# A change to a kernel

A Trainium2 kernel in raw Bass. Each change is traced through the code before it is run; then its result is given, and at the end why.

## The inputs

From the reference program:

~~~python
kernel_name = 'mk_prb_d1_jaxref_r8_866db7'
~~~

The reference program's inputs, by name, type and shape:

~~~text
L0_attn_x: float32 [8, 512, 128]
L0_attn_w_qkv: float32 [128, 3072]
L0_attn_w_out: float32 [1024, 128]
L0_attn_b_out: float32 [128]
L0_attn_logit_scale: float32 [16, 1, 1]
L0_ffn_Wqkv: float32 [6, 128, 3072]
L0_ffn_q_scale: float32 [6, 64]
L0_ffn_k_scale: float32 [6, 64]
L0_ffn_Wo: float32 [6, 1024, 128]
L0_ffn_ln_g: float32 [6, 128]
L0_ffn_ln_b: float32 [6, 128]
L0_ffn_W1: float32 [6, 128, 682]
L0_ffn_b1: float32 [6, 682]
L0_ffn_W2: float32 [6, 341, 128]
L0_ffn_b2: float32 [6, 128]
~~~

## The kernel

This version passes the check below. Parts that the changes do not touch are left out, as marked.

~~~python
from contextlib import ExitStack
import numpy as np
import concourse.bass as bass
from concourse import mybir
P = 128
ALU = mybir.AluOpType
ACT = mybir.ActivationFunctionType
F32 = mybir.dt.float32
I32 = mybir.dt.int32
BF16 = mybir.dt.bfloat16
X = mybir.AxisListType.X
DIM = 128
H, DH = 16, 64
PAIRS = H // 2
INNER = H * DH
WIN = 32
KEYS = 2 * WIN
CST = 3 * 128 + KEYS
SEQ = 512
NU = SEQ // P
NW = P // WIN
QK_SCALE = 8.0
MAX_LOG_SCALE = float(np.log(1.0 / 0.01))
NORM_FLOOR = 1e-24
EPS = 1e-5
FH = int(DIM * 4 * 2 / 3)
CH = [P, P, FH - 2 * P]
NC = len(CH)
ONES_ROW = 96
NEG = -1e30
ROOT_CONSTS = (3.0, 12.0, 768.0)
ROOT_SCALE = 8192.0
RS = 11
RS_POOL = 12
STEPS = PAIRS * NU
NB_ = 8
FOLD = {(0, 3): 0, (1, 0): 1, (1, 2): 2, (1, 3): 3}
class Turn:
    def __init__(self, l, b, c, v, first=False, last=False):
        self.l, self.b, self.c, self.v, self.first, self.last = l, b, c, v, first, last
        self.static = isinstance(b, int)
        self.t = l * (NB_ * NU) + b * NU + c
        self.f1, self.f2 = l * NB_ + b - 1, l * NB_ + b - 2
        self.ahead = v if not self.static or b < NB_ - 1 else 1 - v
    def has(self, k):
        if not self.static:
            return True
        n = self.b * NU + self.c + k
        return (not self.first or n >= 0) and (not self.last or n < NB_ * NU)
    def ffn(self, d):
        if not self.static:
            return True
        return (not self.first or self.b >= d) and (not self.last or self.b - d < NB_)
    def first_batch(self):
        return self.static and self.b == 0
    def finishes(self):
        return self.last and not (self.static and self.b < 2)
    def turn_of(self, b, c):
        return self.static and self.b == b and self.c == c
    def batch(self, d):
        return (self.b + d) % NB_ if self.static else self.b + d
def build(nc, x_in, consts, a_logit, a_bout, a_wqk, a_wv, a_wo, l_wqk, l_wv, l_wo, l_scale, l_w1, l_w2, l_small, out, xd, accd, vd):
    NB = x_in.shape[0]
    L = l_w1.shape[0]
    NBLK = NB * NU
# ... lines 66 to 68 left out
    with ExitStack() as ctx:
        def sb(name, shape, dt=F32):
            return ctx.enter_context(nc.sbuf_tensor(name, shape, dt))
        credits = {}
        def sem(name, credit=0):
            s = ctx.enter_context(nc.semaphore(name))
            credits[name] = (s, credit)
            return s
        def at(name, n):
            return n + credits[name][1]
        x = sb("x", [P, NBLK * DIM])
        acc = sb("acc", [P, NBLK * DIM])
        xnT = sb("xnT", [P, SEQ])
        xs = sb("xs", [P, NU, DIM])
        xT = sb("xT", [P, 2, DIM])
        zero = sb("zero", [WIN, DIM])
        edge = sb("edge", [1, 1])
        xw = sb("xw", [P, NU, DIM])
        qk = sb("qk", [P, 2 * INNER])
        sq = sb("sq", [P, 2 * INNER])
        t12 = sb("t12", [P, 4 * INNER])
        qn = sb("qn", [P, 2 * INNER])
        qT = sb("qT", [P, PAIRS, P])
        kpad = sb("kpad", [P, H, WIN + SEQ])
        es = sb("es", [P, INNER])
        pn = sb("pn", [P, INNER])
        pT = sb("pT", [P, 2, H, WIN])
        y = sb("y", [P, H, P])
        wm = sb("wm", [P, 4 * INNER])
        wv = sb("wv", [P, PAIRS, DIM])
        wo = sb("wo", [P, PAIRS, DIM])
        cst = sb("cst", [P, CST])
        tab = sb("tab", [P, 2, NU, 2, DH])
        tabl = sb("tabl", [P, 2, NU, 2, DH])
        qks = sb("qks", [P, 2, DH])
        mask = sb("mask", [P, H // 2, KEYS], BF16)
        msel = sb("msel", [P, 2, P], BF16)
        ss = sb("ss", [P, 2 * H])
        c15 = sb("c15", [P, 2 * H])
        root_const = sb("root_const", [P, len(ROOT_CONSTS), 2 * H])
        floor_const = sb("floor_const", [P, 2 * H])
        rn = sb("rn", [P, 2 * H])
        rt = sb("rt", [P, 2 * H])
        mx = sb("mx", [P, H])
        den = sb("den", [P, H])
        rden = sb("rden", [P, H])
        sc = sb("sc", [P, H])
        boutb = sb("boutb", [P, DIM])
        st = sb("st", [P, NU, 6])
        agg = sb("agg", [P, NU, 2])
        gap = sb("gap", [P, NU])
        ass = sb("ass", [P, NU * 4])
        arn = sb("arn", [P, NU * 4])
        art = sb("art", [P, NU * 4])
        amx = sb("amx", [P, NU, 2])
        aden = sb("aden", [P, 2, NU, 2])
        ardn = sb("ardn", [P, 2, NU, 2])
        fhalf = sb("fhalf", [P, NU])
        frn = sb("frn", [P, NU])
        frt = sb("frt", [P, NU])
        xsh = sb("xsh", [P, NU, DIM])
        w1 = sb("w1", [P, 2 * FH])
        w1s = sb("w1s", [P, 2 * FH])
        w2 = sb("w2", [P, NC, DIM])
# ... lines 133 to 140 left out
        wqkA = wqkL[0].rearrange("p (a c) -> p a c", a=PAIRS)
        wv0, wo0 = sq[:, INNER:2 * INNER], fh[:, 0:2].rearrange("p c n -> p (c n)")
        eA = t12[:].rearrange("p (j s k) -> p j s k", j=NU, s=2)
        pTA = kpad[:].rearrange("p h c -> p (h c)")[:, 0:4 * NU * SEQ].rearrange("p (v s k q) -> p v s k q", v=2, s=2, k=SEQ // WIN)
        qkA = qn[:].rearrange("p (v u c) -> p v u c", v=2, u=NU)
        qTA, kTA = (qk[:].rearrange("p (i v c) -> p i v c", i=2, v=2)[:, i] for i in range(2))
        wvA, woA = (w[:].rearrange("p a d -> p (a d)") for w in (wv, wo))
        sqA = sq[:, 0:INNER]
        vA = qT[:].rearrange("p (v k) d -> p v k d", v=2)
        ones = pT[:].rearrange("p n h q -> p (n h q)")[:, SEQ:2 * SEQ]
# ... lines 151 to 154 left out
        xnn = pn[:, 0:SEQ]
        fnt = xnT[:]
        fg = qk[:, 0:SEQ]
        fxn = qk[:, 3 * SEQ:4 * SEQ]
        ps = ctx.enter_context(nc.psum_tensor("ps", [P, 8 * 512], F32))
        def bank(n, w=1):
            return ps[:, 512 * n:512 * (n + w)]
# ... lines 162 to 179 left out
        s_wqs = sem("s_wqs")
        s_avg = sem("s_avg")
        s_mask = sem("s_mask")
        s_row = sem("s_row")
# ... lines 184 to 187 left out
        s_tab = sem("s_tab")
        l_fl = sem("l_fl")
        l_gs = sem("l_gs")
        l_rs = sem("l_rs")
        a_st = sem("a_st")
        a_mv = sem("a_mv")
# ... lines 194 to 238 left out
        l_sqk = sem("l_sqk")
        l_ss = sem("l_ss")
        l_rq = sem("l_rq")
        l_rk = sem("l_rk")
        l_rotq = sem("l_rotq")
        l_rotk = sem("l_rotk")
        l_qn = sem("l_qn")
        l_tq = sem("l_tq")
        l_tk = sem("l_tk")
        l_qT = sem("l_qT")
        l_kT = sem("l_kT")
        l_s = sem("l_s")
        l_mx = sem("l_mx")
        l_sub = sem("l_sub")
        l_e = sem("l_e")
        l_den = sem("l_den")
        l_rd = sem("l_rd")
        l_p = sem("l_p")
        l_pT = sem("l_pT")
        l_y = sem("l_y")
        l_y0sb = sem("l_y0sb")
        l_y1sb = sem("l_y1sb")
        l_o = sem("l_o")
        l_x = sem("l_x")
        f_w = sem("f_w")
        f_b = sem("f_b")
        f_bs = sem("f_bs")
        f_zero = sem("f_zero")
        f_ld = sem("f_ld")
        f_st = sem("f_st")
        f_mv = sem("f_mv")
        f_hv = sem("f_hv")
        f_gs = sem("f_gs")
        f_rs = sem("f_rs")
        f_dv = sem("f_dv")
        f_xn = sem("f_xn")
        f_xt = sem("f_xt")
        f_T = sem("f_T")
        f_u = sem("f_u")
        f_g = sem("f_g")
        f_h = sem("f_h")
        f_o = sem("f_o")
        f_x = sem("f_x")
        s_fin = sem("s_fin")
        s_out = sem("s_out")
        def keys(odd, u):
            rows = slice(odd * DH, (odd + 1) * DH)
            return (kpad[rows].rearrange("p (a s) c -> p a s c", s=2)[:, :, odd, WIN + u * P:WIN + (u + 1) * P],
                    pool2[rows].rearrange("p (h c) -> p h c", h=PAIRS))
        def layers(eng, turn):
            def layer(l, v, first=False, last=False):
                for b in range(-1 if first else 0, 2):
                    for c in range(NU):
                        turn(Turn(l, b, c, v, first, last))
                with eng.Fori(2, NB - 1) as b:
                    for c in range(NU):
                        turn(Turn(l, b, c, v, first, last))
                for b in range(NB - 1, NB + 2 if last else NB):
                    for c in range(NU):
                        turn(Turn(l, b, c, v, first, last))
            layer(0, 0, first=True)
            with eng.Fori(0, L // 2 - 1) as pair:
                layer(pair * 2 + 1, 1)
                layer(pair * 2 + 2, 0)
            layer(L - 1, 1, last=True)
        def periods(b, first, last):
            for a in range(-2 if first else 0, PAIRS + 2 if last else PAIRS):
                yield a, b * PAIRS + a, lambda d, a=a: (not first or a + d >= 0) and (not last or a + d < PAIRS)
        def all_batches(eng, attend):
            attend(0, True, False)
            with eng.Fori(1, NB - 1) as b:
                attend(b, False, False)
            attend(NB - 1, False, True)
        def past(eng, s, n):
            if not (isinstance(n, int) and n <= 0):
                eng.wait_ge(s, n)
        def fold_part(s):
            if s.static and not s.last and (s.b, s.c) in FOLD:
                return s.l + 1, 1 - s.v, FOLD[s.b, s.c]
            return None
        def slot(h):
            return h % 2 * PAIRS + h // 2
        def heads(ap, n):
            return ap.rearrange("p (h d) -> p h d", h=n)
        def newton(pool, done, count, root, half, tmp, steps=range(RS_POOL), scaled=False):
            for step in steps:
                const = root_const[:, step // 4] if scaled else c15[:, 0:root.shape[-1]]
                to, a, b, op = ((tmp, root, root, ALU.mult), (tmp, tmp, half, ALU.mult),
                                (tmp, const, tmp, ALU.subtract), (root, root, tmp, ALU.mult))[step % 4]
                if step:
                    pool.wait_ge(done, count * RS_POOL + step)
                nc.gpsimd.tensor_tensor(to, a, b, op).then_inc(done, 1)
        block = ctx.enter_context(nc.Block())
        @block.sync
        def _(sp):
# ... lines 334 to 336 left out
            def load_tokens(b, done):
                sp.dma_start(acc[:, b * SEQ:(b + 1) * SEQ].rearrange("p (k d) -> p k d", k=NU),
                             x_dram[:, b * NU:(b + 1) * NU, :]).then_inc(done, 16)
# ... lines 340 to 349 left out
            def layer_row(ap, l):
                return ap[bass.ds(l, 1)].rearrange("a p n -> (a p) n")
            def layer_projection(l, v):
                sp.dma_start(wqkL[v], layer_row(l_wqk, l)).then_inc(s_wq, 16)
            def layer_value_output(l):
                sp.dma_start(wv[:].rearrange("p h d -> p (h d)"), layer_row(l_wv, l)).then_inc(s_wvo, 16)
                sp.dma_start(wo[:].rearrange("p h d -> p (h d)"), layer_row(l_wo, l)).then_inc(s_wvo, 16)
            def layer_scales(l):
                sp.dma_start(qks[:].rearrange("p a d -> p (a d)"),
                             l_scale[bass.ds(l, 1)].rearrange("a n -> (a n)").partition_broadcast(P)).then_inc(s_wqs, 16)
            def layer_up(l):
                sp.dma_start(w1[:], layer_row(l_w1, l)).then_inc(s_w1, 16)
                sp.dma_start(sm[:], layer_row(l_small, l)).then_inc(s_w1, 16)
            def layer_down(l):
                sp.dma_start(w2[:].rearrange("p c d -> p (c d)"), layer_row(l_w2, l)).then_inc(s_w2, 16)
            def store_tokens(b):
                rows = x[:, bass.ds(b * SEQ, SEQ)].rearrange("p (k d) -> p k d", k=NU)
                to = xd[bass.ds(b, 1)].rearrange("a n d -> (a n) d")
                sp.dma_start(to[WIN:WIN + SEQ, 0:DH].rearrange("(k p) d -> p k d", p=P), rows[:, :, 0:DH]).then_inc(s_xd, 16)
                sp.dma_start(to[WIN + 1:WIN + SEQ + 1, DH:DIM].rearrange("(k p) d -> p k d", p=P),
                             rows[:, :, DH:DIM]).then_inc(s_xd, 16)
# ... lines 371 to 379 left out
            def store_sums(b):
                to, rows = accd[:, bass.ds(b * SEQ, SEQ)], acc[:, bass.ds(b * SEQ, SEQ)]
                sp.wait_ge(a_acc, (b + 1) * PAIRS)
                sp.dma_start(to, rows).then_inc(s_accd, 16)
# ... lines 384 to 408 left out
            def turn(s):
# ... lines 410 to 412 left out
                if s.has(4):
                    past(sp, l_y, t + 1)
                    rows = xd[bass.ds(s.batch(1), 1)].rearrange("a n d -> (a n) d")
                    sp.dma_start(xs[:, c], rows[WIN + c * P:WIN + (c + 1) * P]).then_inc(l_xs[c], 16)
                if c == 2 and s.ffn(2) and not s.finishes():
                    sp.wait_ge(s_xd, 32 * (2 * NB + s.f2 + 1))
                if s.has(3):
# ... lines 420 to 425 left out
                if s.turn_of(0, 3) and not s.last:
                    past(sp, l_pk, s.l * NBLK)
                    if s.first:
                        sp.wait_ge(s_accd, 16 * NB)
# ... lines 430 to 435 left out
                if s.turn_of(1, 2) and s.last:
                    sp.wait_ge(l_o, s.l * NBLK)
                    sp.dma_start(wm[:], accd[:]).then_inc(s_accr, 16)
                if s.turn_of(NB - 1, 0) and not s.last:
                    sp.wait_ge(f_bs, s.l + 1)
                    layer_up(s.l + 1)
                if c == 1 and s.ffn(2):
                    if s.finishes():
                        b = s.batch(-2)
                        sp.wait_ge(s_fin, b + 1)
                        sp.dma_start(out_dram[bass.ds(b, 1)].rearrange("b p k d -> p (b k) d"),
                                     x[:, bass.ds(b * SEQ, SEQ)].rearrange("p (k d) -> p k d", k=NU)).then_inc(s_out, 16)
                    else:
                        sp.wait_ge(f_x, s.f2 + 1)
                        store_tokens(s.batch(-2))
                if c == 3 and s.has(0):
                    b = s.batch(0)
                    rows = x[:, bass.ds(b * SEQ, SEQ)].rearrange("p (k d) -> p k d", k=NU)
                    sp.wait_ge(l_x, t + 1)
                    sp.dma_start(xsh[:, :, 0:DH], rows[:, :, 0:DH]).then_inc(f_ld, 16)
                    sp.dma_start(xsh[1:P, :, DH:DIM], rows[0:P - 1, :, DH:DIM]).then_inc(f_ld, 16)
                    sp.dma_start(xsh[0:1, 1:NU, DH:DIM], rows[P - 1:P, 0:NU - 1, DH:DIM]).then_inc(f_ld, 16)
            layers(sp, turn)
            sp.wait_ge(s_out, 16 * NB)
        @block.gpsimd
        def _(pool):
            nc.gpsimd.memset(zero[:], 0.0).then_inc(s_zero, 1)
            nc.gpsimd.memset(c15[:], 1.5).then_inc(s_avg, 1)
            for k, value in enumerate(ROOT_CONSTS):
                nc.gpsimd.memset(root_const[:, k], value).then_inc(s_avg, 1)
            nc.gpsimd.memset(floor_const[:], NORM_FLOOR).then_inc(s_avg, 1)
            nc.gpsimd.memset(ones, 1.0).then_inc(s_avg, 1)
            pool.wait_ge(s_avg, 3 + len(ROOT_CONSTS))
            def token_root(b):
                pool.wait_ge(a_xg, b + 1)
                newton(pool, a_xr, b, frn[:], fhalf[:], frt[:])
            def normalize_tokens(b):
                tokens = acc[:, bass.ds(b * SEQ, SEQ)]
                past(pool, a_xt, b)
                nc.gpsimd.tensor_tensor(heads(xnn, NU), heads(tokens, NU), agg[:, :, 0:1].to_broadcast([P, NU, DIM]),
                                        ALU.subtract).then_inc(a_dev, 1)
                pool.wait_ge(a_dev, b + 1)
                pool.wait_ge(a_xr, (b + 1) * RS_POOL)
                nc.gpsimd.tensor_tensor(heads(xnn, NU), heads(xnn, NU), frn[:].unsqueeze(2).to_broadcast([P, NU, DIM]),
                                        ALU.mult).then_inc(a_xn, 1)
                nc.gpsimd.tensor_tensor(heads(tokens, NU), heads(tokens, NU), boutb[:].unsqueeze(1).to_broadcast([P, NU, DIM]),
                                        ALU.add).then_inc(a_b, 1)
            def copy_batch(b):
                pool.wait_ge(a_xn, b + 1)
                nc.gpsimd.tensor_copy(x[:, bass.ds(b * SEQ, SEQ)], xnn).then_inc(a_xcp, 1)
            def attend(b, first, last):
                for a, i, has in periods(b, first, last):
                    if has(-1):
                        n = i - 1
                        pool.wait_ge(a_rd, n + 1)
                        past(pool, a_rb, n)
                        nc.gpsimd.tensor_tensor(heads(rdenA, NU * 2), heads(ones, NU * 2),
                                                ardn[:, (a - 1) % 2].rearrange("p u h -> p (u h)").unsqueeze(2)
                                                .to_broadcast([P, NU * 2, DH]), ALU.mult).then_inc(a_rx, 1)
                    if has(2):
                        n, v = i + 2, a % 2
# ... lines 497 to 499 left out
                        groups = qkA[:, v].rearrange("p u c -> p (u c)")
                        nc.gpsimd.tensor_tensor(sqA, groups, groups, ALU.mult).then_inc(a_sq, 1)
                        pool.wait_ge(a_gs, n + 1)
                        newton(pool, a_rs, n, arn[:], ass[:], art[:])
                        root = arn[:].rearrange("p (u c) -> p u c", u=NU)[:, :, 0:2]
                        pool.wait_ge(a_rs, (n + 1) * RS_POOL)
                        nc.gpsimd.tensor_tensor(root, root, sc[:, 2 * c:2 * c + 2].unsqueeze(1).to_broadcast([P, NU, 2]),
                                                ALU.mult).then_inc(a_sr, 1)
                        pool.wait_ge(a_sr, n + 1)
                        nc.gpsimd.tensor_tensor(heads(groups, NU * 4), heads(groups, NU * 4),
                                                arn[:].unsqueeze(2).to_broadcast([P, NU * 4, DH]), ALU.mult).then_inc(a_kn, 1)
                    if a == 3 and not last:
                        token_root(b + 1)
# ... lines 513 to 515 left out
                        copy_batch(b + 1)
            token_root(0)
            pool.wait_ge(s_ld, 16 * 3)
            normalize_tokens(0)
            copy_batch(0)
            all_batches(pool, attend)
            pool.wait_ge(a_acc, NB * PAIRS)
            nc.gpsimd.memset(kpad[:], 0.0).then_inc(s_zero, 1)
            def turn(s):
                c, t = s.c, s.t
                if s.has(1):
                    pool.wait_ge(l_rd, t + 2)
                    past(pool, l_pT, t + 1)
                    nc.gpsimd.tensor_tensor(heads(pn[:], H), heads(es[:], H),
                                            rden[:].unsqueeze(2).to_broadcast([P, H, KEYS]), ALU.mult).then_inc(l_p, 1)
                if s.has(3):
                    pool.wait_ge(l_rq, t + 4)
                    nc.gpsimd.tensor_tensor(t1[:, 0:INNER], t1[:, 0:INNER], t2[:, 0:INNER], ALU.add).then_inc(l_rotq, 1)
                    pool.wait_ge(l_rk, t + 4)
                    nc.gpsimd.tensor_tensor(t1[:, INNER:2 * INNER], t1[:, INNER:2 * INNER], t2[:, INNER:2 * INNER],
                                            ALU.add).then_inc(l_rotk, 1)
                    pool.wait_ge(l_gs, t + 4)
                    newton(pool, l_rs, t + 3, rn[:], ss[:], rt[:], scaled=True)
                if c == 1 and s.ffn(1):
                    n = s.f1
                    pool.wait_ge(f_gs, n + 1)
                    newton(pool, f_rs, n, frn[:], fhalf[:], frt[:])
                    past(pool, f_xt, n)
                    nc.gpsimd.tensor_tensor(heads(fnt, NU), xsh[:], agg[:, :, 0:1].to_broadcast([P, NU, DIM]),
                                            ALU.subtract).then_inc(f_dv, 1)
                    pool.wait_ge(f_dv, n + 1)
                    pool.wait_ge(f_rs, (n + 1) * RS_POOL)
                    nc.gpsimd.tensor_tensor(heads(fnt, NU), heads(fnt, NU), frn[:].unsqueeze(2).to_broadcast([P, NU, DIM]),
                                            ALU.mult).then_inc(f_xn, 1)
            layers(pool, turn)
        @block.scalar
        def _(act):
            act.wait_ge(s_ld, 16 * 3)
            act.activation(mask[:], cst[:, P:P + KEYS].unsqueeze(1).to_broadcast([P, H // 2, KEYS]),
                           ACT.Copy).then_inc(s_mask, 1)
            act.activation(msel[:].rearrange("p a q -> p (a q)"), cst[:, P + KEYS:CST], ACT.Copy).then_inc(s_mask, 1)
            act.wait_ge(s_sc, 1)
            act.activation(sc[:], sc[:], ACT.Exp).then_inc(s_sc, 1)
            act.wait_ge(s_sc, 2)
            act.activation(sc[:], sc[:], ACT.Copy, scale=-1.0).then_inc(s_sc, 1)
            def copy_tokens(b):
                act.wait_ge(a_xt, b + 1)
                act.activation(xnT[:], ps_w, ACT.Copy).then_inc(a_xtsb, 1)
            def exponentials(a, n, j):
                t = n * NU + j
                act.wait_ge(a_mx, t + 1)
                past(act, a_T, t - 3)
                for h in range(2):
                    e = act.activation(eA[:, j, h], bank(j % 2 * 2 + h), ACT.Exp, bias=amx[:, j, h:h + 1], scale=-1.0,
                                       accum_out=aden[:, a % 2, j, h:h + 1])
                e.then_inc(a_e, 1)
# ... lines 572 to 611 left out
            def copy_y(half, src):
                return act.activation(y[:].rearrange("p h (w q) -> p w h q", w=NW)[:, 2 * half:2 * half + 2],
                                      src.rearrange("p (w h q) -> p w h q", w=2, h=H), ACT.Copy)
            def gelu(n, c, layer):
                if c == 0:
                    act.wait_ge(f_bs, layer)
                act.wait_ge(f_u, n * NC + (c + 1))
                past(act, f_h, n * NC + c)
                act.activation(fg[0:CH[c], :], bank(7)[0:CH[c], :], ACT.Gelu,
                               bias=b1s[0:CH[c], NC + c:NC + c + 1]).then_inc(f_g, 1)
            def turn(s):
                c, t = s.c, s.t
                if s.has(3):
                    act.wait_ge(l_pq, t + 4)
                    past(act, l_ss, t + 3)
                    act.activation(sq[:, 0:INNER], pool3, ACT.Square).then_inc(l_sqq, 1)
                if s.has(2):
                    past(act, l_s, t + 2)
# ... lines 630 to 633 left out
                if s.has(3):
                    act.wait_ge(l_pk, t + 4)
                    act.activation(sq[:, INNER:2 * INNER], pool1, ACT.Square).then_inc(l_sqk, 1)
                if s.has(2):
                    if s.turn_of(-1, 2):
# ... lines 639 to 642 left out
                if c == 2 and s.ffn(1):
                    act.wait_ge(f_xt, s.f1 + 1)
                    act.activation(fxn, ps_x, ACT.Copy).then_inc(f_T, 1)
                part = fold_part(s)
# ... lines 647 to 670 left out
        def _(dve):
            def token_statistics(b, blocks):
                for u in blocks:
                    stat = nc.vector.bn_stats(st[:, u], acc[:, bass.ds(b * SEQ + u * P, P)])
                stat.then_inc(a_st, 1)
            def token_moments(b):
                dve.wait_ge(a_st, (b + 1) * 2)
                past(dve, a_dev, b)
                nc.vector.memset(gap[:], 0.0)
                for u in range(NU):
                    stat = nc.vector.bn_aggr(agg[:, u], st[:, u])
                stat.then_inc(a_mv, 1)
            def token_guess(b):
                dve.wait_ge(a_mv, b + 1)
                past(dve, a_xn, b)
                nc.vector.tensor_scalar(fhalf[:], agg[:, :, 1], EPS, 0.5, ALU.add, ALU.mult).then_inc(a_hv, 1)
                dve.wait_ge(a_hv, b + 1)
                nc.vector.tensor_scalar(frn[:].bitcast(I32), fhalf[:].bitcast(I32), -0.5, float(0x5F3759DF - (1 << 22)),
                                        ALU.mult, ALU.add).then_inc(a_xg, 1)
            def smallest(n, j):
                dve.wait_ge(a_s, n * NU + j + 1)
                nc.vector.tensor_reduce(amx[:, j], bank(j % 2 * 2, 2).rearrange("p (s k) -> p s k", s=2), X,
                                        ALU.min).then_inc(a_mx, 1)
            def transpose_weights(a, n, j):
                dve.wait_ge(a_e, n * NU + j + 1)
                if j == 0:
                    past(dve, a_y, n - 1)
                nc.vector.transpose(pTA[:, a % 2, :, :, j * WIN:(j + 1) * WIN],
                                    eA[:, j].rearrange("p s (k c) -> p s k c", c=WIN)).then_inc(a_T, 1)
            def attend(b, first, last):
                for a, i, has in periods(b, first, last):
                    if has(-2):
# ... lines 703 to 706 left out
                        nc.vector.tensor_tensor(oTA[:, a % 2].rearrange("p (j g q) -> p j g q", j=NU, g=NW),
                                                ps_heads[:, :, 0:P].rearrange("p g (j q) -> p j g q", j=NU),
                                                rB.rearrange("p (j g q) -> p j g q", j=NU, g=NW), ALU.mult).then_inc(a_ysb, 1)
                    if has(0):
                        smallest(i, 0)
# ... lines 712 to 723 left out
                    if has(-2):
# ... lines 725 to 727 left out
                        if (a - 2) % PAIRS == 0:
                            dve.wait_ge(a_b, b + 1)
                        else:
                            dve.wait_ge(a_acc, n)
                        nc.vector.tensor_tensor(tokens, tokens, ps_w, ALU.add).then_inc(a_acc, 1)
                    if has(2):
                        n = i + 2
                        dve.wait_ge(a_sq, n + 1)
                        past(dve, a_kn, n)
                        nc.vector.tensor_reduce(ass[:], heads(sqA, NU * 4), X, ALU.add).then_inc(a_ss, 1)
                        dve.wait_ge(a_ss, n + 1)
                        nc.vector.tensor_scalar(ass[:], ass[:], NORM_FLOOR, 0.5, ALU.max, ALU.mult).then_inc(a_fl, 1)
                        dve.wait_ge(a_fl, n + 1)
                        nc.vector.tensor_scalar(arn[:].bitcast(I32), ass[:].bitcast(I32), -0.5,
                                                float(0x5F3759DF - (1 << 22)), ALU.mult, ALU.add).then_inc(a_gs, 1)
                    if has(0):
                        smallest(i, 2)
# ... lines 745 to 762 left out
            def scale_tables(l):
                dve.wait_ge(s_wqs, (l + 1) * 16)
                nc.vector.tensor_tensor(tabl[:, 0].rearrange("p b c d -> p b (c d)"), tab[:, 0].rearrange("p b c d -> p b (c d)"),
                                        qks[:].rearrange("p c d -> p (c d)").unsqueeze(1).to_broadcast([P, NU, 2 * DH]),
                                        ALU.mult)
                for lo, hi in ((0, DH // 2), (DH // 2, 0)):
                    t = nc.vector.tensor_tensor(tabl[:, 1, :, :, lo:lo + DH // 2], tab[:, 1, :, :, lo:lo + DH // 2],
                                                qks[:, :, hi:hi + DH // 2].unsqueeze(1).to_broadcast([P, NU, 2, DH // 2]),
                                                ALU.mult)
                t.then_inc(s_tab, 1)
                dve.wait_ge(s_tab, l + 1)
            def rotate(i, u, src, done):
                half = slice(i * INNER, (i + 1) * INNER)
                q3, t13, t23 = heads(src, H), heads(t1[:, half], H), heads(t2[:, half], H)
                nc.vector.tensor_tensor(t13, q3, tabl[:, 0, u, i].unsqueeze(1).to_broadcast([P, H, DH]), ALU.mult)
                swapped = src.rearrange("p (h s d) -> p h s d", h=H, s=2)[:, :, ::-1, :]
                nc.vector.tensor_tensor(t23.rearrange("p h (s d) -> p h s d", s=2), swapped,
                                        tabl[:, 1, u, i].rearrange("p (s d) -> p s d", s=2).unsqueeze(1)
                                        .to_broadcast([P, H, 2, DH // 2]), ALU.mult).then_inc(done, 1)
            def statistics(n):
                dve.wait_ge(f_ld, (n + 1) * 48)
                for k in range(NU):
                    stat = nc.vector.bn_stats(st[:, k], xsh[:, k])
                stat.then_inc(f_st, 1)
                dve.wait_ge(f_st, n + 1)
                nc.vector.memset(gap[:], 0.0)
                for k in range(NU):
                    stat = nc.vector.bn_aggr(agg[:, k], st[:, k])
                stat.then_inc(f_mv, 1)
                dve.wait_ge(f_mv, n + 1)
                nc.vector.tensor_scalar(fhalf[:], agg[:, :, 1], EPS, 0.5, ALU.add, ALU.mult).then_inc(f_hv, 1)
                dve.wait_ge(f_hv, n + 1)
                nc.vector.tensor_scalar(frn[:].bitcast(I32), fhalf[:].bitcast(I32), -0.5, float(0x5F3759DF - (1 << 22)),
                                        ALU.mult, ALU.add).then_inc(f_gs, 1)
            def gate(n, c):
                dve.wait_ge(f_g, n * NC + (c + 1))
                if c == 0:
                    past(dve, f_o, n)
                nc.vector.scalar_tensor_tensor(out=fh[0:CH[c], c], in0=bank(6)[0:CH[c], :], scalar=b1s[0:CH[c], c:c + 1],
                                               in1=fg[0:CH[c], :], op0=ALU.add, op1=ALU.mult).then_inc(f_h, 1)
            def ffn_bias(l):
                dve.wait_ge(s_w1, (l + 1) * 32)
                past(dve, f_u, l * NB * NC)
                nc.vector.tensor_scalar(w1s[:], w1[:], sm[:, 0:1], None, ALU.mult).then_inc(f_w, 1)
                dve.wait_ge(f_b, l + 1)
                for half in range(2):
                    c0 = half * NC
                    nc.vector.tensor_tensor(b1s[:, c0:c0 + NC - 1], sm[:, 2 + c0:1 + c0 + NC], ps_x[:, c0:c0 + NC - 1], ALU.add)
                    last = nc.vector.tensor_tensor(b1s[0:CH[-1], c0 + NC - 1:c0 + NC], sm[0:CH[-1], 1 + c0 + NC:2 + c0 + NC],
                                                   ps_x[0:CH[-1], c0 + NC - 1:c0 + NC], ALU.add)
                last.then_inc(f_bs, 1)
                dve.wait_ge(f_bs, l + 1)
            def turn(s):
                c, t = s.c, s.t
                if s.has(1):
                    dve.wait_ge(l_e, t + 2)
                    nc.vector.tensor_reduce(den[:], heads(es[:], H), X, ALU.add).then_inc(l_den, 1)
                    dve.wait_ge(l_den, t + 2)
                    nc.vector.reciprocal(rden[:], den[:]).then_inc(l_rd, 1)
                if s.turn_of(NB - 1, 1) and not s.last:
                    scale_tables(s.l + 1)
                if s.has(3):
                    u = (c + 3) % NU
                    dve.wait_ge(l_sqq, t + 4)
                    past(dve, l_qn, t + 3)
                    rotate(0, u, pool3, l_rq)
                    dve.wait_ge(l_sqk, t + 4)
                    rotate(1, u, pool1, l_rk)
                    nc.vector.tensor_reduce(ss[:], heads(sq[:], 2 * H), X, ALU.add).then_inc(l_ss, 1)
                if s.has(0):
                    dve.wait_ge(l_o, t + 1)
                    xb = x[:, bass.ds((s.b * NU + c) * DIM, DIM)]
                    nc.vector.tensor_tensor(xb, xb, ps_o, ALU.add).then_inc(l_x, 1)
                if s.has(3):
                    dve.wait_ge(l_ss, t + 4)
                    nc.vector.tensor_tensor(ss[:], ss[:], floor_const[:], ALU.max).then_inc(l_fl, 1)
                    dve.wait_ge(l_fl, t + 4)
                    nc.vector.tensor_scalar(rn[:].bitcast(I32), ss[:].bitcast(I32), -0.5, float(0x5F3759DF),
                                            ALU.mult, ALU.add).then_inc(l_gs, 1)
                if c == 1 and s.ffn(1):
                    statistics(s.f1)
                if s.has(1):
                    dve.wait_ge(l_p, t + 2)
                    past(dve, l_y, t + 1)
                    nc.vector.transpose(pT[:].rearrange("p n h q -> p n h q"),
                                        pn[:].rearrange("p (h n k) -> p n h k", h=H, n=2)).then_inc(l_pT, 1)
                if c == 0 and s.ffn(2):
                    gate(s.f2, 2)
                if c == 1 and s.ffn(2):
                    n = s.f2
                    dve.wait_ge(f_o, n + 1)
                    xb = x[:, bass.ds(s.batch(-2) * SEQ, SEQ)]
                    nc.vector.tensor_tensor(xb, xb, bank(7), ALU.add).then_inc(f_x, 1)
                    if s.finishes():
                        dve.wait_ge(f_x, n + 1)
                        dve.wait_ge(s_accr, 16)
                        nc.vector.tensor_tensor(xb, xb, wm[:, bass.ds(s.batch(-2) * SEQ, SEQ)], ALU.add).then_inc(s_fin, 1)
                if s.turn_of(1, 1):
                    ffn_bias(s.l)
                if c >= 2 and s.ffn(1):
                    gate(s.f1, c - 2)
                if s.has(2):
                    dve.wait_ge(l_s, t + 3)
                    nc.vector.tensor_reduce(mx[:], heads(pool1, H), X, ALU.max).then_inc(l_mx, 1)
                    dve.wait_ge(l_mx, t + 3)
                    past(dve, l_p, t + 2)
                    nc.vector.tensor_tensor(heads(es[:], H), heads(pool1, H),
                                            mx[:].unsqueeze(2).to_broadcast([P, H, KEYS]), ALU.subtract).then_inc(l_sub, 1)
                if s.has(3):
                    dve.wait_ge(l_rs, (t + 4) * RS_POOL)
                    dve.wait_ge(l_rotq, t + 4)
                    dve.wait_ge(l_rotk, t + 4)
                    past(dve, l_tk, t + 3)
                    nc.vector.tensor_tensor(heads(qn[:], 2 * H), heads(t1, 2 * H),
                                            rn[:].unsqueeze(2).to_broadcast([P, 2 * H, DH]), ALU.mult).then_inc(l_qn, 1)
            dve.wait_ge(s_tb, 16)
            scale_tables(0)
            dve.wait_ge(s_avg, 3 + len(ROOT_CONSTS))
            layers(dve, turn)
        @block.tensor
        def _(pe):
            def products(q, a, b, to_bank):
                for h in range(H):
                    to = slot(h)
                    if to // 4 == q:
                        rows = slice(h % 2 * DH, (h % 2 + 1) * DH)
                        m = nc.tensor.matmul(to_bank[:, to % 4 * DIM:(to % 4 + 1) * DIM], a[rows, h // 2], b[rows, h // 2],
                                             start=True, stop=True)
                m.then_inc(s_m, 1)
            def fold(n, q):
                pe.wait_ge(s_wvo, n * 32)
                products(q, wv, wo, ps_x)
            def fold_first(q):
                pe.wait_ge(s_wv0, 32)
                pe.wait_ge(a_e, NB * STEPS - (q < 2))
                products(q, wv0.rearrange("p (h d) -> p h d", h=PAIRS), wo0.rearrange("p (h d) -> p h d", h=PAIRS), bank(q))
            def project(src, i, v, pool):
                for s in range(2):
                    m = nc.tensor.matmul(pool[:, s * 512:(s + 1) * 512], src,
                                         wqkL[v][:, i * INNER + s * 512:i * INNER + (s + 1) * 512], start=True, stop=True)
                return m
            def transposes(i, pool, src, half=None):
                for a in range(PAIRS) if half is None else range(half * 4, half * 4 + 4):
                    t = nc.tensor.transpose(pool[:, a * P:(a + 1) * P], src[:, i * INNER + a * P:i * INNER + (a + 1) * P], ident)
                return t
            pe.wait_ge(s_ld, 16 * 3)
            pe.wait_ge(s_wa, 48)
            def transpose_tokens(b):
                pe.wait_ge(a_xn, b + 1)
                for u in range(NU):
                    t = nc.tensor.transpose(ps_w[:, u * P:(u + 1) * P], xnn[:, u * P:(u + 1) * P], ident)
                t.then_inc(a_xt, 1)
            def scores(a, i, j):
                t = i * NU + j
                if j == 0:
                    pe.wait_ge(a_qT, i + 1)
                    pe.wait_ge(a_kT, i + 1)
                past(pe, a_e, t - 1)
                for h in range(2):
                    rows = slice(h * DH, (h + 1) * DH)
                    m = nc.tensor.matmul(bank(j % 2 * 2 + h), qTA[rows, a % 2, j * P:(j + 1) * P], kTA[rows, a % 2],
                                         start=True, stop=True)
                m.then_inc(a_s, 1)
            def values_times(v, part):
                for k in range(part * 8, part * 8 + 8):
                    for h in range(2):
                        cols = slice(h * DH, (h + 1) * DH)
                        for g in range(NW):
                            rows = slice(g * WIN, (g + 1) * WIN)
                            m = nc.tensor.matmul(ps_heads[cols, g, 0:P], vrep[v][rows, k, cols], pTA[rows, v, h, k],
                                                 start=(k == 0), stop=(k == SEQ // WIN - 1), skip_group_check=True)
                return m
            def has(n0, d):
                return n0 is None or 0 <= n0 + d < NB * PAIRS
            def project_pair(m2, e, c, n0=None):
                i = m2 * 2 + e
                if has(n0, 0):
                    scores(e, i, 0)
                if has(n0, 2):
# ... lines 942 to 948 left out
                    for u in range(NU):
                        m = nc.tensor.matmul((ps_q, ps_k)[u // 2][:, u % 2 * 256:(u % 2 + 1) * 256], xnT[:, u * P:(u + 1) * P],
                                             wqkL[0][:, bass.ds(c * 256, 256)], start=True, stop=True)
                        if u % 2 == 1:
                            m.then_inc(a_p, 1)
                    past(pe, a_vsb, n)
                    past(pe, a_rB, i - 1)
                    for u in range(NU):
                        m = nc.tensor.matmul(ps_v[:, u * P:(u + 1) * P], xnT[:, u * P:(u + 1) * P],
                                             wvA[:, bass.ds(c * DIM, DIM)], start=True, stop=True)
                    m.then_inc(a_v, 1)
                if has(n0, 0):
                    scores(e, i, 1)
            def attend_pair(m2, e, c, n0=None):
                i = m2 * 2 + e
                if has(n0, 1):
                    n = i + 1
                    pe.wait_ge(a_kn, n + 1)
                    for part, src, done in ((0, ps_q, a_tq), (1, ps_k, a_tk)):
                        if has(n0, 2):
                            pe.wait_ge(a_qk, (n + 1) * 2 + part + 1)
                        else:
                            past(pe, a_ysb, i - 1)
                        for u in range(NU):
# ... lines 973 to 1029 left out
            def windows_times(u, pools):
                for new in range(2):
                    for w in range(NW):
                        rows = slice(w * WIN, (w + 1) * WIN)
                        m = nc.tensor.matmul(pools[w // 2][:, w % 2 * 512:(w % 2 + 1) * 512], (xs if new else xw)[rows, u],
                                             pT[rows, new].rearrange("p h q -> p (h q)"), start=(new == 0), stop=(new == 1),
                                             skip_group_check=True)
                return m
            def ffn_transpose(n):
                pe.wait_ge(f_xn, n + 1)
                for k in range(NU):
                    t = nc.tensor.transpose(ps_x[:, k * P:(k + 1) * P], fnt[:, k * P:(k + 1) * P], ident)
                t.then_inc(f_xt, 1)
            def tokens_transposed(s):
                if s.has(2):
                    pe.wait_ge(l_qT, 2 * s.t + 6)
                pe.wait_ge(l_xT, s.t + 4 if s.has(4) else L * NBLK)
                ffn_transpose(s.f1)
            def ffn_up(n, c):
                pe.wait_ge(f_T, n + 1)
                past(pe, f_x, n)
                past(pe, f_h, n * NC + c)
                for half in range(2):
                    m = nc.tensor.matmul(bank(6 + half)[0:CH[c], :],
                                         w1s[:, half * FH + c * P:half * FH + c * P + CH[c]], fxn, start=True, stop=True)
                m.then_inc(f_u, 1)
            def ffn_down(n):
                pe.wait_ge(f_h, (n + 1) * NC)
                for k in range(NU):
                    for c in range(NC):
                        rows = P if c < NC - 1 else ONES_ROW + 1
                        m = nc.tensor.matmul(bank(7)[:, k * DIM:(k + 1) * DIM], fh[0:rows, c, k * P:(k + 1) * P],
                                             w2[0:rows, c], start=(c == 0), stop=(c == NC - 1))
                m.then_inc(f_o, 1)
            def ffn_bias(l):
                pe.wait_ge(s_w1, (l + 1) * 32)
                for half in range(2):
                    for c in range(NC):
                        col = half * NC + c
                        m = nc.tensor.matmul(ps_x[0:CH[c], col:col + 1],
                                             w1[:, half * FH + c * P:half * FH + c * P + CH[c]], sm[:, 1:2], start=True, stop=True)
                m.then_inc(f_b, 1)
            def turn(s):
                c, t = s.c, s.t
                part = fold_part(s)
                if s.has(2):
                    pe.wait_ge(l_qn, t + 3)
                    past(pe, l_y1sb, t + 1)
                    if s.has(3):
# ... lines 1079 to 1098 left out
                if part is not None:
                    n, v, q = part
                    if c == 2 and s.ffn(1):
                        pe.wait_ge(f_T, s.f1 + 1)
                    if s.has(2):
                        pe.wait_ge(l_qT, 2 * t + 6)
# ... lines 1105 to 1122 left out
                if s.has(4):
# ... lines 1124 to 1132 left out
                    if c == 2 and s.ffn(1):
                        pe.wait_ge(f_T, s.f1 + 1)
                    nc.tensor.transpose(ps_x[:, 0:P], xs[:, c], ident).then_inc(l_xt, 1)
                if s.has(2):
# ... lines 1137 to 1155 left out
                if s.has(1):
                    u = (c + 1) % NU
                    pe.wait_ge(l_pT, t + 2)
                    pe.wait_ge(l_xw[u], (s.l * NB + s.b + (2 if c == 3 else 1)) * 16)
                    past(pe, l_x, t + 1)
                    if s.has(2):
# ... lines 1162 to 1167 left out
                if s.has(4):
# ... lines 1169 to 1172 left out
                    if c >= 2 and s.ffn(1):
                        pe.wait_ge(f_h, s.f1 * NC + (c - 1))
                    pe.wait_ge(l_xT, t + 5)
                    if s.turn_of(NB - 1, 0):
# ... lines 1177 to 1186 left out
                    project(xT[:, c % 2], 1, s.ahead, pool1).then_inc(l_pk, 1)
            pe.wait_ge(s_avg, 1)
            pe.wait_ge(s_mask, 2)
            pe.wait_ge(s_row, 2)
# ... lines 1191 to 1215 left out
def pairs_of_heads(w):
    lead = w.shape[:-2]
    n = w.shape[-1]
    w = w.reshape(*lead, PAIRS, P, n)
    return np.ascontiguousarray(np.moveaxis(w, -3, -2)).reshape(*lead, P, PAIRS * n)
def kernel(**inputs):
# ... lines 1222 to 1226 left out
    L = wqkv.shape[0]
# ... lines 1228 to 1256 left out
    aps = {k: nc.dram_tensor(f"in_{k}", v.shape, F32, kind="ExternalInput").ap() for k, v in arrays.items()}
    out = nc.dram_tensor("out_0_dram", x_in.shape, F32, kind="ExternalOutput").ap()
    xd = nc.dram_tensor("tokens_dram", [x_in.shape[0], WIN + SEQ + WIN, DIM], F32, kind="Internal").ap()
    accd = nc.dram_tensor("sums_dram", [P, x_in.shape[0] * SEQ], F32, kind="Internal").ap()
    vd = nc.dram_tensor("values_dram", [PAIRS, SEQ, DIM], F32, kind="Internal").ap()
# ... lines 1262 to 1265 left out
~~~

## The check

Each version is built for the chip and then run in the instruction-level simulator with its race detector on. The run must end, and the outputs must be finite and agree with the reference within bounds. A version can fail by a data race, a semaphore race, a deadlock, NaN or inf, wrong values, a read of memory that it has not written, or a refusal by the build. The simulator fills memory that was never written with NaN and refuses most reads of bytes that still belong to an earlier tile. The race detector takes semaphore waits and drains, with what follows from them, as order. Queue order serves between TensorE's matmuls and transposes, except in the row-tile case below; on another engine it does not order a compute instruction's write after an earlier compute instruction's read, whatever the distance. It also counts as data races, when nothing orders them, two engines on one PSUM bank and 32-partition quadrant, reads included; two matmuls from different row tiles of one tiling mode into one bank and quadrant; and two Pool instructions in which different Q7 cores both read or both write the same 16 partitions, the cores being counted from each operand's start partition. A wait on an engine's compute instruction covers its earlier compute instructions. Most reads of SBUF or PSUM bytes last written under another tensor's name are refused, padding included.

## Change 1, to the kernel above

~~~diff
--- before.py
+++ after.py
@@ -103,12 +103,12 @@
         qks = sb("qks", [P, 2, DH])
         mask = sb("mask", [P, H // 2, KEYS], BF16)
         msel = sb("msel", [P, 2, P], BF16)
-        ss = sb("ss", [P, 2 * H])
+        ss = sb("ss", [P, 2 * H + NU])
         c15 = sb("c15", [P, 2 * H])
-        root_const = sb("root_const", [P, len(ROOT_CONSTS), 2 * H])
+        root_const = sb("root_const", [P, len(ROOT_CONSTS), 2 * H + NU])
         floor_const = sb("floor_const", [P, 2 * H])
-        rn = sb("rn", [P, 2 * H])
-        rt = sb("rt", [P, 2 * H])
+        rn = sb("rn", [P, 2 * H + NU])
+        rt = sb("rt", [P, 2 * H + NU])
         mx = sb("mx", [P, H])
         den = sb("den", [P, H])
         rden = sb("rden", [P, H])
@@ -268,8 +268,6 @@
         f_st = sem("f_st")
         f_mv = sem("f_mv")
         f_hv = sem("f_hv")
-        f_gs = sem("f_gs")
-        f_rs = sem("f_rs")
         f_dv = sem("f_dv")
         f_xn = sem("f_xn")
         f_xt = sem("f_xt")
@@ -464,8 +462,9 @@
             for k, value in enumerate(ROOT_CONSTS):
                 nc.gpsimd.memset(root_const[:, k], value).then_inc(s_avg, 1)
             nc.gpsimd.memset(floor_const[:], NORM_FLOOR).then_inc(s_avg, 1)
+            nc.gpsimd.memset(ss[:], 1.0).then_inc(s_avg, 1)
             nc.gpsimd.memset(ones, 1.0).then_inc(s_avg, 1)
-            pool.wait_ge(s_avg, 3 + len(ROOT_CONSTS))
+            pool.wait_ge(s_avg, 4 + len(ROOT_CONSTS))
             def token_root(b):
                 pool.wait_ge(a_xg, b + 1)
                 newton(pool, a_xr, b, frn[:], fhalf[:], frt[:])
@@ -534,18 +533,19 @@
                     pool.wait_ge(l_rk, t + 4)
                     nc.gpsimd.tensor_tensor(t1[:, INNER:2 * INNER], t1[:, INNER:2 * INNER], t2[:, INNER:2 * INNER],
                                             ALU.add).then_inc(l_rotk, 1)
-                    pool.wait_ge(l_gs, t + 4)
-                    newton(pool, l_rs, t + 3, rn[:], ss[:], rt[:], scaled=True)
+                roots = t + 4 if s.has(3) else L * NBLK + 1
+                if s.has(3) or c == 1 and s.ffn(1):
+                    pool.wait_ge(l_gs, roots)
+                    newton(pool, l_rs, roots - 1, rn[:], ss[:], rt[:], scaled=True)
                 if c == 1 and s.ffn(1):
                     n = s.f1
-                    pool.wait_ge(f_gs, n + 1)
-                    newton(pool, f_rs, n, frn[:], fhalf[:], frt[:])
+                    pool.wait_ge(f_mv, n + 1)
                     past(pool, f_xt, n)
                     nc.gpsimd.tensor_tensor(heads(fnt, NU), xsh[:], agg[:, :, 0:1].to_broadcast([P, NU, DIM]),
                                             ALU.subtract).then_inc(f_dv, 1)
                     pool.wait_ge(f_dv, n + 1)
-                    pool.wait_ge(f_rs, (n + 1) * RS_POOL)
-                    nc.gpsimd.tensor_tensor(heads(fnt, NU), heads(fnt, NU), frn[:].unsqueeze(2).to_broadcast([P, NU, DIM]),
+                    pool.wait_ge(l_rs, roots * RS_POOL)
+                    nc.gpsimd.tensor_tensor(heads(fnt, NU), heads(fnt, NU), rn[:, 2 * H:].unsqueeze(2).to_broadcast([P, NU, DIM]),
                                             ALU.mult).then_inc(f_xn, 1)
             layers(pool, turn)
         @block.scalar
@@ -790,10 +790,7 @@
                     stat = nc.vector.bn_aggr(agg[:, k], st[:, k])
                 stat.then_inc(f_mv, 1)
                 dve.wait_ge(f_mv, n + 1)
-                nc.vector.tensor_scalar(fhalf[:], agg[:, :, 1], EPS, 0.5, ALU.add, ALU.mult).then_inc(f_hv, 1)
-                dve.wait_ge(f_hv, n + 1)
-                nc.vector.tensor_scalar(frn[:].bitcast(I32), fhalf[:].bitcast(I32), -0.5, float(0x5F3759DF - (1 << 22)),
-                                        ALU.mult, ALU.add).then_inc(f_gs, 1)
+                nc.vector.tensor_scalar(ss[:, 2 * H:], agg[:, :, 1], EPS, ROOT_SCALE * ROOT_SCALE, ALU.add, ALU.mult).then_inc(f_hv, 1)
             def gate(n, c):
                 dve.wait_ge(f_g, n * NC + (c + 1))
                 if c == 0:
@@ -828,19 +825,25 @@
                     rotate(0, u, pool3, l_rq)
                     dve.wait_ge(l_sqk, t + 4)
                     rotate(1, u, pool1, l_rk)
-                    nc.vector.tensor_reduce(ss[:], heads(sq[:], 2 * H), X, ALU.add).then_inc(l_ss, 1)
+                if c == 1 and s.ffn(1):
+                    statistics(s.f1)
+                if s.has(3):
+                    nc.vector.tensor_reduce(ss[:, 0:2 * H], heads(sq[:], 2 * H), X, ALU.add).then_inc(l_ss, 1)
                 if s.has(0):
                     dve.wait_ge(l_o, t + 1)
                     xb = x[:, bass.ds((s.b * NU + c) * DIM, DIM)]
                     nc.vector.tensor_tensor(xb, xb, ps_o, ALU.add).then_inc(l_x, 1)
                 if s.has(3):
                     dve.wait_ge(l_ss, t + 4)
-                    nc.vector.tensor_tensor(ss[:], ss[:], floor_const[:], ALU.max).then_inc(l_fl, 1)
+                    nc.vector.tensor_tensor(ss[:, 0:2 * H], ss[:, 0:2 * H], floor_const[:], ALU.max).then_inc(l_fl, 1)
                     dve.wait_ge(l_fl, t + 4)
+                if c == 1 and s.ffn(1):
+                    dve.wait_ge(f_hv, s.f1 + 1)
+                if c == 2 and s.ffn(1):
+                    dve.wait_ge(f_xn, s.f1 + 1)
+                if s.has(3) or c == 1 and s.ffn(1):
                     nc.vector.tensor_scalar(rn[:].bitcast(I32), ss[:].bitcast(I32), -0.5, float(0x5F3759DF),
                                             ALU.mult, ALU.add).then_inc(l_gs, 1)
-                if c == 1 and s.ffn(1):
-                    statistics(s.f1)
                 if s.has(1):
                     dve.wait_ge(l_p, t + 2)
                     past(dve, l_y, t + 1)
@@ -874,10 +877,10 @@
                     dve.wait_ge(l_rotk, t + 4)
                     past(dve, l_tk, t + 3)
                     nc.vector.tensor_tensor(heads(qn[:], 2 * H), heads(t1, 2 * H),
-                                            rn[:].unsqueeze(2).to_broadcast([P, 2 * H, DH]), ALU.mult).then_inc(l_qn, 1)
+                                            rn[:, 0:2 * H].unsqueeze(2).to_broadcast([P, 2 * H, DH]), ALU.mult).then_inc(l_qn, 1)
             dve.wait_ge(s_tb, 16)
             scale_tables(0)
-            dve.wait_ge(s_avg, 3 + len(ROOT_CONSTS))
+            dve.wait_ge(s_avg, 4 + len(ROOT_CONSTS))
             layers(dve, turn)
         @block.tensor
         def _(pe):
~~~

### Trace

1. Hunks in order.
- Buffers: `ss`, `rn`, `rt` grow from 32 to `2 * H + NU` = 36 columns; each plane of `root_const` also grows to 36.
- Semaphores: `f_gs` and `f_rs` are removed.
- Pool start: adds `memset(ss[:], 1.0)` on `s_avg`; the waits become 4 + 3.
- Pool turn: one `newton` on the 36 columns now serves the head norms and the feed-forward norm. The wait and step counts come from `roots`. The feed-forward part waits `f_mv`, `f_dv` and `l_rs`, and reads `rn[:, 2 * H:]`.
- DVE `statistics`: writes `ss[:, 2 * H:]` (count `f_hv`); its guess is gone.
- DVE turn: `statistics` moves up, `ss` ops are sliced to 0:32, waits on `f_hv` and `f_xn` are added, and the guess runs on all 36 columns also when only the feed-forward needs it.
- DVE `qn` multiply: reads `rn[:, 0:2 * H]`; the final `s_avg` wait becomes 7.

2. Space and shapes. Growth is 4 columns × 4 bytes × (3 buffers + 3 planes) = 96 bytes per partition, which is small. In `newton` the scaled constant is `root_const[:, step // 4]`, shape [P, 36], matching `rn`, `ss` and `rt`. The tensors are fp32 in SBUF, and Pool may read and write SBUF. Legal.

3. Is the arithmetic right for the four new columns? With s in `ss` and a guess r near 1/sqrt(s), the steps give r(3 − s r²) ≈ 2/sqrt(s). Then s r² is 4, 12 − 4 = 8 gives 16/sqrt(s), and 768 − 256 = 512 gives 8192/sqrt(s). `statistics` stores (var + EPS) × 8192², so the result is 1/sqrt(var + EPS). The multiplier fits.

4. Who writes `ss[:, 32:36]` before the first read? The Pool memset does, under that name. Increments of `s_avg` number 1 (c15) + 3 (roots) + 1 (floor) + 1 (ss) + 1 (ones) = 7, which is 4 + 3. Both Pool and DVE wait for 7. The first guess therefore reads 1.0 there. Closed by `dve.wait_ge(s_avg, 4 + len(ROOT_CONSTS))`.

5. Counts on the first trips. At layer 0, b = −1, c = 1: n = −4 + 1 + 3 = 0, so `has(3)` holds, t = −3, and `roots` = 1. DVE raises `l_gs` to 1, Pool waits for 1, and `newton` runs with count 0, raising `l_rs` to 12. `ffn(1)` is false since b < 1. At b = 1, c = 1 of layer 0, t = 5: `roots` = 9, and the single root carries both norms. `f1` = 0; `f_hv` ≥ 1 precedes the guess. Consistent.

6. Does DVE's write to `ss[:, 32:36]` in turn c = 1 meet Pool's previous `newton` still reading `ss`? In the prior turn DVE ended with `dve.wait_ge(l_rs, (t + 4) * RS_POOL)`, so those Pool reads are finished. Is `rn[:, 32:36]` overwritten at c = 2 while Pool reads it for `f_xn`? The new `dve.wait_ge(f_xn, s.f1 + 1)` stands before the guess. Both close.

7. Does the moved `statistics` or the `f_xn` wait form a cycle? `f_ld` for batch b − 1 is issued by SP at c == 3 of that batch after `l_x` of that turn, which DVE has already raised. `f_xn` at c = 2 needs Pool through its turn c = 1. That needs `l_rd`, `l_pT`, `l_rq`, `l_rk`, `l_gs`, `f_mv` and an older `f_xt`; DVE's signals among these all come from turns already issued. No cycle appears in the printed lines; parts of SP's and PE's turns are left out.

8. Removed waits: Pool's on `f_gs` and `f_rs`. `f_mv` replaces the first for `agg`, and `l_rs` the second for the root. In a middle turn (dynamic b, `has` always True), `roots` = t + 4 grows by one per turn, so each wait names its own increment.

9. The tail: how many turns take the branch `else L * NBLK + 1`? In the last layer, with NB = 8 (the value `NB_` carries), the static tail is b = 7, 8, 9.
- b = 7, c = 0: n = 28 + 0 + 3 = 31 < 32, so `has(3)` holds, t = L·32 − 4, and `roots` = L·32.
- b = 7, c = 1: n = 32, so `has(3)` is false. `ffn(1)` tests 7 − 1 = 6 < 8, true. `roots` = L·32 + 1.
- b = 8, c = 1: n = 36, so `has(3)` is false. `ffn(1)` tests 7 < 8, true. `roots` = L·32 + 1 again.
- b = 9, c = 1: 8 < 8 is false, so nothing runs.
Two turns therefore use one constant.

10. First of the two (b = 7, c = 1). DVE raises `l_gs` to L·32 + 1. Pool waits for exactly that and runs `newton` with count L·32, taking `l_rs` from 12·L·32 to 12·(L·32 + 1). The multiply waits for that value. Correct.

11. Second (b = 8, c = 1). DVE runs `statistics(f1)`, writes `ss[:, 32:36]`, then guesses into `rn`, raising `l_gs` to L·32 + 2. Pool's `pool.wait_ge(l_gs, roots)` asks only for L·32 + 1, reached at b = 7. Could another Pool wait hold it back? Pool's turn is printed whole:
- b = 7, c = 2 has `has(1)` (n = 31), with waits on `l_rd` and `l_pT`.
- b = 7, c = 3 and b = 8, c = 0 do nothing (n ≥ 32, no feed-forward).
- At b = 8, c = 1, the only wait before the first `tensor_tensor` of `newton` is the satisfied `l_gs`.
`pool.wait_ge(f_mv, n + 1)` comes after the whole `newton`.

12. Does DVE order itself after Pool instead? DVE's `f_xn` wait at b = 7, c = 2 covers only the seventh batch's root. At b = 8, c = 1, before the guess it waits `f_ld`, `f_st`, `f_mv` and `f_hv`; none comes from Pool's second tail `newton`. So DVE's write of `rn` and its write of `ss[:, 32:36]` stand unordered against Pool's reads of `rn` and `ss` and its rewrites of `rn`. The Trainium skill's architecture overview says engines run in parallel and synchronize only through semaphores, so nothing else supplies the order.

13. Inside that second `newton`, the waits `count * RS_POOL + step` are also already met, since count is unchanged. The final `l_rs` wait is equally stale. Pool can finish on batch 6's data and normalize batch 7 with a wrong root, so wrong values could follow too.

14. Ranking. The missing order at b = 8, c = 1 exists on every schedule and lies on `rn` and `ss`, between DVE and Pool. It is a data race before any output comparison. The increments that meet the stale wait are not ambiguous, so a semaphore race is less fitting; the waits all get satisfied, so no hang is expected. The forecast is a data race at the final feed-forward batch.

Verdict before the run: it fails with a data race (chance of passing: 4 in 100).

### Result

The version failed with a data race.

~~~text
RaceCondition: Single-core race (core 0)
READ(rt) without proper synchronization with prior op WRITE(rt) which is Pool instruction #4153, but this READ is only synchronized with Pool instructions through #4150.
Prior Instruction I-6021 :  PL TensorTensor wait:S[l_gs]>=193 out=[dt.float32@rt_set:[[36, 128], [1, 36]]] in=[dt.float32@rn_set:[[36, 128], [1, 36]], dt.float32@rn_set:[[36, 128], [1, 36]]] op=AluOpType.mult  update:S[l_rs]++1
Current Instruction I-6023 :  PL TensorTensor wait:S[l_rs]>=2305 out=[dt.float32@rt_set:[[36, 128], [1, 36]]] in=[dt.float32@rt_set:[[36, 128], [1, 36]], dt.float32@ss_set:[[36, 128], [1, 36]]] op=AluOpType.mult  update:S[l_rs]++1
~~~

## Trying a fix

Steps 9 to 13 found it. I-6021 is step 0 of the second tail `newton`, still asking 193; I-6023 is its step 1, whose 2305 = 192 × 12 + 1 was met by the first, so #4153 goes unawaited. The fallback needs one count per tail turn.

~~~diff
--- before.py
+++ after.py
@@ -534,5 +534,5 @@
                     nc.gpsimd.tensor_tensor(t1[:, INNER:2 * INNER], t1[:, INNER:2 * INNER], t2[:, INNER:2 * INNER],
                                             ALU.add).then_inc(l_rotk, 1)
-                roots = t + 4 if s.has(3) else L * NBLK + 1
+                roots = t + 4 if s.has(3) else L * NBLK + s.b - NB + 2
                 if s.has(3) or c == 1 and s.ffn(1):
                     pool.wait_ge(l_gs, roots)
~~~

At b = 7 and 8 the fallback becomes L * NBLK + 1 and + 2. The second root then waits for `l_gs` 194, its inner waits start at 2317, and its multiply waits for 2328. The second guess already follows `f_xn`, so `rn` and `ss` are free by then. No count total changes. A left-out line or the accuracy of the shared root could still hide a second fault, though none shows in the printed lines. Chance of passing: 90 in 100.

The patched version passed the check.

The patched version passed, so the run bears out the count; it was not run on a chip. The patch cures the fault: each tail turn waits for its own root. It keeps the merged `newton` and gives up only an early start that was never safe. The printed lines show no second fault, and the moved `statistics` and new `f_xn` wait were tested only together with the rest.

## Why change 1 failed

The rule comes from the check: apart from TensorE's queue order, order comes from waits and drains, so a read must follow its producer through some wait or drain, directly or by what follows from it; where the producer is a compute instruction, a wait on a later compute instruction of its engine serves too. A wait whose count earlier increments had already reached gives no order after a later producer. Before the change the feed-forward root counted by batch, with `f_gs` at n + 1 and `f_rs` from count n, so each tail batch had its own values.

A chip is likely harmed (not run). Each Q7 core reads its own partitions of `rt`, so the reported pair alone may be harmless. The stale `l_gs` wait, however, lets Pool start before DVE's guess, and the Trainium skill's architecture overview says that engines synchronize only through semaphores.

The trace in hindsight. The deciding steps are 9 to 11, which found the constant shared by b = 7 and b = 8, and step 13, which saw that the inner `l_rs` waits were already met.

Step 14 names a real pair but leaves out the reported one: "lies on `rn` and `ss`, between DVE and Pool". The message names `rt`, Pool against Pool. Step 13 had that stale wait in hand but drew only wrong values from it. The DVE against Pool pair follows from the same line; the message does not report it, and the patched version orders it because Pool waits for 194.

The passing run supports step 7, which rested partly on left-out lines, along with the seeding and arithmetic of steps 3 and 4.

Step 6 gives a reason that does not reach b = 8, c = 1. The turn before it has no `has(3)`, so DVE did not end that turn with the `l_rs` wait. There the `f_xn` wait of b = 7, c = 2 is what puts DVE's write to `ss` after the first tail `newton`.

To carry over. When two users of a computation are merged under one running semaphore count, run by hand the turns that only one of them needs. Check that each wait there, the outer one and every inner step wait, asks for a count that earlier turns have not already reached, unless another wait or a drain gives the order.
